# Recurrent neighbour aggregation moved from a full-float matmul to a scaled f32r-plus-fp16 split, with matching rescaling of the aggregates and fused weights

A Trainium2 kernel in raw Bass, reviewed for correctness before it was run.

## The reference

~~~python
import numpy as np
import jax
import jax.numpy as jnp
def _softmax(x, axis=-1):
    return jax.nn.softmax(x, axis=axis)
def _gelu(x):
    return jax.nn.gelu(x, approximate=True)
def _silu(x):
    return jax.nn.silu(x)
def _sigmoid(x):
    return jax.nn.sigmoid(x)
def _layernorm(x, axis=-1, eps=1e-05):
    m = jnp.mean(x, axis=axis, keepdims=True)
    v = jnp.var(x, axis=axis, keepdims=True)
    return (x - m) / jnp.sqrt(v + eps)
def _scatter_add(tgt, idx, src, axis=0):
    return tgt.at[idx].add(src)
def _segment_sum(src, seg, n):
    return jax.ops.segment_sum(src, seg, n)
kernel_name = 'mk_adj_resnorm_d2_adj_r2_7dd7e8'
def setup_inputs(seed: int=0):
    np.random.seed(seed)
    _w = jnp.asarray
    def _rec_inputs():
        import jax
        import jax.numpy as jnp
        _gk = jax.random.key(seed)
        x = -8.015e-05 + 0.9999 * jax.random.normal(jax.random.fold_in(_gk, 1), (64, 128, 128), jnp.float32)
        _w = (1.0 + jnp.arange(128, dtype=jnp.float32)) ** (-0.5)
        _w = _w / _w.mean()
        _pij = jnp.clip(0.0625 * _w[:, None] * _w[None, :], 0.0, 1.0)
        _a = jax.random.uniform(jax.random.fold_in(_gk, 2), (64, 128, 128)) < _pij
        _a = jnp.logical_or(_a, jnp.swapaxes(_a, -1, -2))
        _a = jnp.logical_or(_a, jnp.eye(128, dtype=bool))
        _af = _a.astype(jnp.float32)
        _af = _af * jax.random.uniform(jax.random.fold_in(_gk, 3), (64, 128, 128), jnp.float32, 0.05, 0.999837)
        adj = _af
        _nm = jnp.ones((64, 128), dtype=bool)
        nodemask = jnp.where(_nm, 1.0, 0.0).astype(jnp.float32)
        return (x, adj, nodemask)
    x, adj, nodemask = _rec_inputs()
    def _L0_gnn_setup():
        import jax, jax.numpy as jnp
        import numpy as np
        GROUPS = [list(range(25)), [0, 1, 2, 3, 4, 5, 6, 7, 8], [0, 9, 10, 11, 12, 13, 14], [6, 7, 8, 12, 13, 14], [3, 4, 5, 9, 10, 11]]
        B, N, D_IN, D_HID = (4096, 25, 128, 256)
        def _graph_conv(x, adj, W, b):
            n = adj.shape[-1]
            A = adj + jnp.eye(n, dtype=adj.dtype)
            deg = jnp.sum(A, axis=-1)
            deg_safe = jnp.where(deg == 0, 1.0, deg)
            dinv = jnp.where(deg == 0, 0.0, deg_safe ** (-0.5))
            norm_adj = dinv[:, :, None] * A * dinv[:, None, :]
            support = jnp.einsum('bnd,de->bne', x, W)
            out = jnp.einsum('bnm,bme->bne', norm_adj, support) + b
            return jax.nn.relu(out)
        key = jax.random.key(seed)
        ks = jax.random.split(key, 7)
        s1 = float(np.sqrt(6.0 / (D_IN + D_HID)))
        s2 = float(np.sqrt(6.0 / (D_HID + D_IN)))
        return {'x': jax.random.normal(ks[0], (B, N, D_IN), dtype=jnp.float32), 'adj': jax.random.uniform(ks[1], (B, N, N), dtype=jnp.float32), 'W1': jax.random.uniform(ks[2], (5, D_IN, D_HID), jnp.float32, -s1, s1), 'b1': jnp.zeros((5, D_HID), dtype=jnp.float32), 'W2': jax.random.uniform(ks[3], (5, D_HID, D_IN), jnp.float32, -s2, s2), 'b2': jnp.zeros((5, D_IN), dtype=jnp.float32), 'fusion_w': jnp.ones((5,), dtype=jnp.float32)}
    _L0_gnn_all = _L0_gnn_setup()
    _L0_gnn_in = {k: v for k, v in _L0_gnn_all.items() if k in ('W1', 'b1', 'W2', 'b2', 'fusion_w')}
    del _L0_gnn_all
    def _L1_gnn_setup():
        import jax, jax.numpy as jnp
        import numpy as np
        B, N, D, C, L = (64, 256, 128, 128, 5)
        EDGE_P = 0.02
        def _gru_cell(m, h, w_ih, w_hh, b_ih, b_hh):
            gi = m @ w_ih.T + b_ih
            gh = h @ w_hh.T + b_hh
            i_r, i_z, i_n = jnp.split(gi, 3, axis=-1)
            h_r, h_z, h_n = jnp.split(gh, 3, axis=-1)
            r = jax.nn.sigmoid(i_r + h_r)
            z = jax.nn.sigmoid(i_z + h_z)
            n = jnp.tanh(i_n + r * h_n)
            return (1.0 - z) * n + z * h
        key = jax.random.key(seed)
        ks = jax.random.split(key, 8)
        x = jax.random.normal(ks[0], (B, N, D), dtype=jnp.float32)
        adj = (jax.random.uniform(ks[1], (B, N, N)) < EDGE_P).astype(jnp.float32)
        mask = jnp.ones((B, N), dtype=jnp.float32)
        s = 1.0 / np.sqrt(C).astype(np.float32)
        weight = jax.random.uniform(ks[2], (L, C, C), minval=-s, maxval=s, dtype=jnp.float32)
        w_ih = jax.random.uniform(ks[3], (3 * C, C), minval=-s, maxval=s, dtype=jnp.float32)
        w_hh = jax.random.uniform(ks[4], (3 * C, C), minval=-s, maxval=s, dtype=jnp.float32)
        b_ih = jax.random.uniform(ks[5], (3 * C,), minval=-s, maxval=s, dtype=jnp.float32)
        b_hh = jax.random.uniform(ks[6], (3 * C,), minval=-s, maxval=s, dtype=jnp.float32)
        return dict(x=x, adj=adj, mask=mask, weight=weight, w_ih=w_ih, w_hh=w_hh, b_ih=b_ih, b_hh=b_hh)
    _L1_gnn_all = _L1_gnn_setup()
    _L1_gnn_in = {k: v for k, v in _L1_gnn_all.items() if k in ('weight', 'w_ih', 'w_hh', 'b_ih', 'b_hh')}
    del _L1_gnn_all
    return {'x': x, 'adj': adj, 'nodemask': nodemask, 'L0_gnn_W1': _L0_gnn_in['W1'], 'L0_gnn_b1': _L0_gnn_in['b1'], 'L0_gnn_W2': _L0_gnn_in['W2'], 'L0_gnn_b2': _L0_gnn_in['b2'], 'L0_gnn_fusion_w': _L0_gnn_in['fusion_w'], 'L1_gnn_weight': _L1_gnn_in['weight'], 'L1_gnn_w_ih': _L1_gnn_in['w_ih'], 'L1_gnn_w_hh': _L1_gnn_in['w_hh'], 'L1_gnn_b_ih': _L1_gnn_in['b_ih'], 'L1_gnn_b_hh': _L1_gnn_in['b_hh']}
def reference(x, adj, nodemask, L0_gnn_W1, L0_gnn_b1, L0_gnn_W2, L0_gnn_b2, L0_gnn_fusion_w, L1_gnn_weight, L1_gnn_w_ih, L1_gnn_w_hh, L1_gnn_b_ih, L1_gnn_b_hh):
    import jax
    import jax.numpy as jnp
    def _L0_gnn_ref(x, adj, W1, b1, W2, b2, fusion_w):
        import jax, jax.numpy as jnp
        import numpy as np
        GROUPS = [list(range(25)), [0, 1, 2, 3, 4, 5, 6, 7, 8], [0, 9, 10, 11, 12, 13, 14], [6, 7, 8, 12, 13, 14], [3, 4, 5, 9, 10, 11]]
        B, N, D_IN, D_HID = (4096, 25, 128, 256)
        def _graph_conv(x, adj, W, b):
            n = adj.shape[-1]
            A = adj + jnp.eye(n, dtype=adj.dtype)
            deg = jnp.sum(A, axis=-1)
            deg_safe = jnp.where(deg == 0, 1.0, deg)
            dinv = jnp.where(deg == 0, 0.0, deg_safe ** (-0.5))
            norm_adj = dinv[:, :, None] * A * dinv[:, None, :]
            support = jnp.einsum('bnd,de->bne', x, W)
            out = jnp.einsum('bnm,bme->bne', norm_adj, support) + b
            return jax.nn.relu(out)
        norm_w = jax.nn.softmax(fusion_w)
        fused = jnp.zeros_like(x)
        for g, idx_list in enumerate(GROUPS):
            idx = jnp.asarray(idx_list)
            x_g = x[:, idx, :]
            adj_g = adj[:, idx][:, :, idx]
            h = _graph_conv(x_g, adj_g, W1[g], b1[g])
            out_g = _graph_conv(h, adj_g, W2[g], b2[g])
            fused = fused.at[:, idx, :].add(norm_w[g] * out_g)
        return fused
    def _L1_gnn_ref(x, adj, mask, weight, w_ih, w_hh, b_ih, b_hh):
        import jax, jax.numpy as jnp
        import numpy as np
        B, N, D, C, L = (64, 256, 128, 128, 5)
        EDGE_P = 0.02
        def _gru_cell(m, h, w_ih, w_hh, b_ih, b_hh):
            gi = m @ w_ih.T + b_ih
            gh = h @ w_hh.T + b_hh
            i_r, i_z, i_n = jnp.split(gi, 3, axis=-1)
            h_r, h_z, h_n = jnp.split(gh, 3, axis=-1)
            r = jax.nn.sigmoid(i_r + h_r)
            z = jax.nn.sigmoid(i_z + h_z)
            n = jnp.tanh(i_n + r * h_n)
            return (1.0 - z) * n + z * h
        A = (adj != 0).astype(x.dtype)
        h = x
        for l in range(weight.shape[0]):
            m = jnp.einsum('bnd,de->bne', h, weight[l])
            agg = jnp.einsum('bij,bid->bjd', A, m)
            h = _gru_cell(agg, h, w_ih, w_hh, b_ih, b_hh)
        return h * mask[..., None]
    x = _layernorm(x + _L0_gnn_ref(x, adj, L0_gnn_W1, L0_gnn_b1, L0_gnn_W2, L0_gnn_b2, L0_gnn_fusion_w), axis=-1)
    x = _layernorm(x + _L1_gnn_ref(x, adj, nodemask, L1_gnn_weight, L1_gnn_w_ih, L1_gnn_w_hh, L1_gnn_b_ih, L1_gnn_b_hh), axis=-1)
    return x
_drawn_inputs = setup_inputs
def setup_inputs(seed=0):
    import zlib
    import numpy as np
    out = dict(_drawn_inputs(seed))
    spreads = {'L0_gnn_b1': (0.0, 0.1), 'L0_gnn_b2': (0.0, 0.1), 'L0_gnn_fusion_w': (1.0, 0.2)}
    factors = {}
    for name, (base, spread) in spreads.items():
        noise = np.random.default_rng([zlib.crc32(name.encode()), seed]).standard_normal(out[name].shape)
        drawn = base * np.exp(spread * noise) if base else spread * noise
        out[name] = jnp.asarray(drawn.astype(out[name].dtype))
    for name, factor in factors.items():
        out[name] = (out[name] * factor).astype(out[name].dtype)
    return out
~~~

## The kernel before

This version passed the check below.

Parts that the change does not touch are left out, as marked.

~~~python
import concourse.bass as bass
from concourse import mybir
from contextlib import ExitStack
B, N, D = 64, 128, 128
GROUPS = [list(range(25)), [0, 1, 2, 3, 4, 5, 6, 7, 8], [0, 9, 10, 11, 12, 13, 14],
          [6, 7, 8, 12, 13, 14], [3, 4, 5, 9, 10, 11]]
NG = len(GROUPS)
FN = 25
NP = 32
PACK = 128 // NP
HID = 256
HC = HID // 128
LAYERS = 5
GATES = 3 * D
EPS = 1e-5
CB = 16
CHUNKS = B // CB
SB = 4
SLOTS = CB // SB
COLS = SB * N
WINDOWS = LAYERS * SLOTS * CHUNKS
PER = LAYERS * SLOTS
TILES = [(0, 4, b) for b in range(0, CB, 4)] + [(1, 8, 0), (1, 8, 8)] + [(g, 16, 0) for g in (2, 3, 4)]
NT = len(TILES)
ROWS = [len(GROUPS[g]) * k for g, k, _ in TILES]
TA = [t for t in range(NT) if TILES[t][0] == 0]
TB = [t for t in range(NT) if TILES[t][0] != 0]
OFF = {}
# ... lines 29 to 33 left out
COLS_A, COLS_B = sum(ROWS[t] for t in TA), sum(ROWS[t] for t in TB)
def runs(nodes):
# ... lines 36 to 41 left out
    return [tuple(r) for r in out]
def visit_of(k):
    return (k // PER) * SLOTS + k % SLOTS
def layer_of(k):
# ... lines 46 to 54 left out
        self.feed = self.out == "step" or self.enter is not None
        self.left = visit_of(k - 2) if self.out == "leave" else None
        self.turned = None if self.out != "step" else (k - 2) // PER * (PER - SLOTS) + (k - 2) % PER
class Plan:
    Y, HA, HB, SA, SB, OA, OB, GATHER, BACK, REST = 3, 4, 5, 6, 7, 7, 8, 9, 10, (12, 13)
    ROWS = 17
    DEGREES, POWER, SCALED, SPREAD = 8, 10, 11, 12
    ONES = {2: 0, 5: 1, 11: 2, 13: 3}
    STATS1 = {11: 0, 14: 1, 15: 2, 16: 3}
    APPLY1 = {12: [(0, 0)], 13: [(0, 1)], 15: [(1, 0)], 16: [(1, 1), (2, 0)], 17: [(2, 1), (3, 0)], 18: [(3, 1)]}
    STATS2 = {3: 0, 4: 1, 6: 2, 7: 3}
    APPLY2 = {4: [(0, 0)], 5: [(0, 1)], 6: [(1, 0)], 7: [(1, 1)], 9: [(2, 0), (2, 1)], 10: [(3, 0)], 11: [(3, 1)]}
HALVES = (range(SB // 2), range(SB // 2, SB))
EVERY = range(SB)
def made(k):
    return k + 2 if k % PER == SLOTS - 1 else k if k % PER == SLOTS else k + 1
def first_window(visit):
    return visit // SLOTS * PER + visit % SLOTS
def coming_in(k):
    return ALL_WINDOWS[k].enter if 2 <= k < WINDOWS else None
def next_chunk(w):
    return w.sg + 1 if w.sg + 1 < CHUNKS else None
def stats1(w):
    c = next_chunk(w)
    return None if c is None or w.i not in Plan.STATS1 else c * SLOTS + Plan.STATS1[w.i]
def apply1(w):
    c = w.sg if w.i < 2 else w.sg + 1
    return [] if c == 0 or c >= CHUNKS else [(c * SLOTS + j, HALVES[h]) for j, h in Plan.APPLY1.get(w.i, [])]
def stats2(w):
    return None if w.sg == 0 or w.i not in Plan.STATS2 else (w.sg - 1) * SLOTS + Plan.STATS2[w.i]
def apply2(w):
    return [] if w.sg == 0 else [((w.sg - 1) * SLOTS + j, HALVES[h]) for j, h in Plan.APPLY2.get(w.i, [])]
ALL_WINDOWS = [Window(k) for k in range(WINDOWS)]
def build(nc, x, adj, nodemask, W1, b1, W2, b2, fusion_w, weight, w_ih, w_hh, b_ih, b_hh, out):
    f32, f32r = mybir.dt.float32, mybir.dt.float32r
    ALU, ACT, AX = mybir.AluOpType, mybir.ActivationFunctionType, mybir.AxisListType
    ctx = ExitStack()
    with ctx:
        ctx.enter_context(nc.allow_non_contiguous_dma(reason="small rows of the adjacency"))
        def sb(name, shape, dt=f32):
            return ctx.enter_context(nc.sbuf_tensor(name, shape, dt))
        def sem(name):
            return ctx.enter_context(nc.semaphore(name))
        xn = sb("xn", [128, B, D])
        an = sb("an", [128, B + 1, N], f32r)
        raw = sb("raw", [128, CB, N])
        hT = sb("hT", [128, SLOTS, COLS])
        hhi = sb("hhi", [128, SLOTS, COLS], f32r)
        hlo = sb("hlo", [128, SLOTS, COLS], f32r)
        nat = sb("nat", [128, SB, D])
        er = sb("er", [128, 2, 2, SB, D], f32r)
        ghi = sb("ghi", [128, 2, COLS], f32r)
        glo = sb("glo", [128, 2, COLS], f32r)
        rg = sb("rg", [128, 2, COLS])
        zg = sb("zg", [128, 2, COLS])
        cg = sb("cg", [128, 2, COLS])
        ng = sb("ng", [128, 2, COLS])
        dg = sb("dg", [128, 2, COLS])
        wh = sb("wh", [128, 2, GATES], f32r)
        wf = sb("wf", [128, LAYERS, 2, GATES], f32r)
        ident = sb("ident", [128, 128])
        w1 = sb("w1", [128, NG, HID])
# ... lines 117 to 162 left out
        P = [ctx.enter_context(nc.psum_tensor(f"p{i}", [128, 512], f32)) for i in range(5)]
        PGL = ctx.enter_context(nc.psum_tensor("pgl", [128, 2 * 512], f32))
        P += [PGL[:, 0:512], PGL[:, 512:1024]]
        P.append(ctx.enter_context(nc.psum_tensor("p7", [128, 512], f32)))
        PR, PH, PZ, PI, PT, PG, PL, PM = P
        both = PGL[:].rearrange("p (q o n) -> p q o n", q=SB, o=2)
        SUMS, STATE = both[:, :, 0, :], both[:, :, 1, :]
        def by_graph(ap):
            return ap.rearrange("p (q n) -> p q n", q=SB)
        WF_BANKS = (3, 4, 6, 0, 3)
        ALONE = dict(adj=(P[0], P[2]), y=(P[5], P[4]), ha=(P[0], P[2]), hb=(P[5], P[3]), s=(P[4], P[1], P[0]),
                     o=(P[2], P[5]))
        BACK0 = (P[4], P[1], P[7], P[2])
        SHARED = dict(adj=(PL, PM), y=(PL, PM), ha=(PL, PM), hb=(PL, PM), s=(PL, PM, PL), o=(PM, PL), f=PM)
# ... lines 177 to 180 left out
        BI = NG * HC + NG
# ... lines 182 to 190 left out
        ident_ok, ac_zero, dve_c, pool_c, exp_ok = map(sem, ("ident_ok", "ac_zero", "dve_c", "pool_c", "exp_ok"))
        prep_t, prep_a, prep_f, prep_hi, prep_lo, fw_ok, b_ok = map(sem, (
            "prep_t", "prep_a", "prep_f", "prep_hi", "prep_lo", "fw_ok", "b_ok"))
        prep_c, deg_ok, pow_ok, am_ok, bda_ok, bdb_ok = map(sem, ("prep_c", "deg_ok", "pow_ok", "am_ok", "bda_ok", "bdb_ok"))
        t_ps, y_ps, h_ps, s_ps, o_ps, f_ps = map(sem, ("t_ps", "y_ps", "h_ps", "s_ps", "o_ps", "f_ps"))
        na_ok, nb_ok, ya_ok, yb_ok, ha_ok, hb0_ok, hb1_ok, sa_ok, sb_ok, oa_ok, ob_ok, x_ok, a_ok = map(sem, (
            "na_ok", "nb_ok", "ya_ok", "yb_ok", "ha_ok", "hb0_ok", "hb1_ok", "sa_ok", "sb_ok", "oa_ok", "ob_ok", "x_ok", "a_ok"))
        r_ps, i_ps, z_ps, T_ps, X_ps, F_ps, G_ps = map(sem, ("r_ps", "i_ps", "z_ps", "T_ps", "X_ps", "F_ps", "G_ps"))
        r_ok, z_ok, n_ok, t1_ok, c_ok, d_ok, e_ok, h_ok = map(sem, ("r_ok", "z_ok", "n_ok", "t1_ok", "c_ok", "d_ok", "e_ok", "h_ok"))
        hi_ok, lo_ok, nat_ok, ghi_ok, glo_ok = map(sem, ("hi_ok", "lo_ok", "nat_ok", "ghi_ok", "glo_ok"))
        bn1, ln1_st, ln1_rs, ln1_ok, sum_ok, bn2, ln2_st, ln2_rs, ln2_ok, out_ok = map(sem, (
            "bn1", "ln1_st", "ln1_rs", "ln1_ok", "sum_ok", "bn2", "ln2_st", "ln2_rs", "ln2_ok", "out_ok"))
        ehi_ok, ehi_act, elo_ok, raw_in = sem("ehi_ok"), sem("ehi_act"), sem("elo_ok"), sem("raw_in")
        gathered, dev1, dev2, ln1_dve, ln1_pool, hT_ok, ln2_dve = map(sem, (
            "gathered", "dev1", "dev2", "ln1_dve", "ln1_pool", "hT_ok", "ln2_dve"))
        eps_ok, sd_ok = sem("eps_ok"), sem("sd_ok")
        inv_ok, last_rs, ln2_pool = sem("inv_ok"), sem("last_rs"), sem("ln2_pool")
        block = ctx.enter_context(nc.Block())
        def tile_rows(dram, c, t):
            g, k, b0 = TILES[t]
            for i, v, n in runs(GROUPS[g]):
                yield i * k, n * k, dram[c * CB + b0:c * CB + b0 + k, v:v + n, :].rearrange("k n d -> n k d")
        def load_adj_rows(eng, c, tiles, done):
            for t in tiles:
                for r0, n, src in tile_rows(adj, c, t):
# ... lines 216 to 237 left out
        SP_ADJ, ACT_ADJ, POOL_ADJ = TB[0:2] + TB[3:4] + TA[0:1], TB[2:3] + TA[1:2], TB[4:5] + TA[2:4]
        SP_ADJ1, POOL_ADJ1 = TA, TB
        XT_SP, XT_POOL = TB[0:3], TB[3:5]
# ... lines 241 to 253 left out
        ADDS = 5
# ... lines 255 to 303 left out
        def _(pool):
# ... lines 305 to 320 left out
            def spread(c):
                pool.wait_ge(am_ok, c + 1)
                if c:
# ... lines 324 to 326 left out
                    nc.gpsimd.tensor_tensor(d, a_t.unsqueeze(3).to_broadcast([ROWS[0], 4, FN, 4]),
                                            ksel[4][0:ROWS[0], :].unsqueeze(1).unsqueeze(1).to_broadcast([ROWS[0], 4, FN, 4]),
                                            ALU.mult).then_inc(bda_ok, 1)
                for t0, nt, pieces in ((4, 2, [(0, 0, 1, 9)]), (6, 1, [(0, 0, 1, 1), (1, 9, 1, 6)]),
                                       (7, 1, [(0, 6, 2, 3)]), (8, 1, [(0, 3, 2, 3)])):
# ... lines 332 to 355 left out
            def low_rows(k):
                visit = ALL_WINDOWS[k].enter
                half = 2 * (visit // SLOTS - 1) + visit % 2 + 1
                pool.wait_ge(ehi_ok if visit % SLOTS < 2 else ehi_act, half)
                pool.wait_ge(G_ps, k + 1)
                nc.gpsimd.tensor_tensor(er[:, visit % 2, 1], xn[:, visit * SB:(visit + 1) * SB, :], er[:, visit % 2, 0],
                                        ALU.subtract).then_inc(elo_ok, 1)
            def norm1(visit):
                o = visit % SLOTS
# ... lines 365 to 369 left out
            def deviation(ag, rs, nm, done, visit):
                nc.gpsimd.tensor_scalar(rs, ag[:, :, 1], EPS, 1.0, ALU.add, ALU.mult).then_inc(done, 1)
                nc.gpsimd.tensor_scalar(nm, ag[:, :, 0], -1.0, 0.0, ALU.mult, ALU.add).then_inc(done, 1)
                pool.wait_ge(done, 3 * visit + 1)
                nc.gpsimd.tensor_tensor(rs, rs, minus_half[:, 0:SB], ALU.pow).then_inc(done, 1)
# ... lines 375 to 400 left out
            for w in ALL_WINDOWS:
# ... lines 402 to 408 left out
                pool.wait_ge(n_ok, w.k + 1)
                nc.gpsimd.tensor_tensor(dg[:, w.k % 2, :], hT[:, w.slot, :], ng[:, w.k % 2, :], ALU.subtract).then_inc(d_ok, 1)
                if w.k == 0:
                    deviation1(3)
# ... lines 413 to 433 left out
            last.then_inc(ln2_pool, 1)
        @block.scalar
        def _(act):
            act.dma_start(wir, w_ih.rearrange("(c e) d -> e c d", c=3)).then_inc(wir_in, 16)
            act.wait_ge(ac_zero, 1)
            load_adj_rows(act, 0, ACT_ADJ, ac_act_in)
            act.dma_start(wl, weight.rearrange("l c e -> c l e")).then_inc(wl_in, 16)
            act.dma_start(whr, w_hh.rearrange("(c e) d -> e c d", c=3)).then_inc(whr_in, 16)
            def load_rows(r0, src):
                act.dma_start(rows[r0:r0 + src.shape[0], :], src).then_inc(w_in, 16)
            def high_weights(l):
                act.wait_ge(prep_f, l + 1)
                nc.scalar.copy(wf[:, l, 0, :], P[WF_BANKS[l]][:, 0:GATES]).then_inc(prep_hi, 1)
                if l >= 2:
                    nc.scalar.copy(kept[:, l - 2, :], P[WF_BANKS[l]][:, 0:GATES]).then_inc(kept_ok, 1)
            def adjacency(c):
                act.wait_ge(t_ps, 2 * c + 1)
                bank = banks(c)["adj"][0]
                for t in TA:
                    r, o = ROWS[t], OFF[t]
                    nc.scalar.activation(na[0:r, o:o + r], bank[0:r, o:o + r], ACT.Identity,
                                         scale=dinv[0:r, c, t:t + 1]).then_inc(na_ok, 1)
            def neighbours(c):
                act.wait_ge(y_ps, 2 * c + 1)
                nc.scalar.copy(ya[:], banks(c)["y"][0][:, 0:COLS_A]).then_inc(ya_ok, 1)
            def hidden_a(c):
                for h in range(HC):
# ... lines 461 to 468 left out
            def second_a(c):
                act.wait_ge(s_ps, 3 * c + 1)
                if c == 1:
                    act.wait_ge(prep_lo, 6)
                nc.scalar.copy(s2[0:ROWS[0], 0:4, :],
                               banks(c)["s"][0][0:ROWS[0], :].rearrange("p (t d) -> p t d", t=4)).then_inc(sa_ok, 1)
            def output_a(c):
                act.wait_ge(o_ps, 2 * c + 1)
                nc.scalar.activation(fused[:].rearrange("p (t k n) -> p t k n", k=PACK, n=NP)[:, :, :, 0:FN],
                                     banks(c)["o"][0][:, 0:COLS_A].rearrange("p (t n k) -> p t k n", t=4, n=FN),
                                     ACT.Relu, bias=fb2[:, 0:1], scale=fw[:, 0:1]).then_inc(oa_ok, 1)
            def output_b(c):
                act.wait_ge(o_ps, 2 * c + 2)
                for g in range(1, NG):
                    a, b = group_cols(g)
                    nc.scalar.activation(part[:, a:b], banks(c)["o"][1][:, a:b], ACT.Relu, bias=fb2[:, g:g + 1],
                                         scale=fw[:, g:g + 1]).then_inc(ob_ok, 1)
            def norm1(visit, some=EVERY):
                o = visit % SLOTS
# ... lines 488 to 507 left out
            act.wait_ge(prep_t, 1)
            nc.scalar.copy(wit, P[0][:, 0:GATES]).then_inc(wit_ok, 1)
            act.wait_ge(prep_t, 2)
            nc.scalar.copy(wlt[:, 0:4, :], P[2][:].rearrange("p (l d) -> p l d", l=4))
            nc.scalar.copy(wlt[:, 4, :], P[3][:, GATES:512]).then_inc(wlt_ok, 1)
            act.dma_start(w1[:], W1.rearrange("g d h -> d g h")).then_inc(w1_in, 16)
            high_weights(0)
# ... lines 515 to 521 left out
            act.wait_ge(prep_t, 4)
            nc.scalar.copy(biasc[:], P[3][:, 128:128 + NG * HC + NG + 6]).then_inc(prep_a, 1)
            act.wait_ge(prep_t, 3)
            nc.scalar.copy(wh[:, 0, :], P[1][:, 0:GATES]).then_inc(prep_hi, 1)
            act.wait_ge(prep_a, 1)
            hidden_a(0)
# ... lines 528 to 534 left out
            high_weights(4)
            nc.scalar.copy(maskc[:], P[3][:, GATES:GATES + B]).then_inc(prep_a, 1)
            def high_state(visit, bank):
                if visit < SLOTS:
                    act.wait_ge(X_ps, visit + 1)
                    nc.scalar.copy(hhi[:, visit % SLOTS, :], bank[:]).then_inc(hi_ok, 1)
                else:
                    act.wait_ge(glo_ok, first_window(visit) + 1)
                    nc.scalar.copy(by_graph(hhi[:, visit % SLOTS, :]), STATE).then_inc(hi_ok, 1)
            def state(visit, bank):
                if visit < SLOTS:
                    act.wait_ge(lo_ok, visit + 1)
                    nc.scalar.copy(hT[:, visit % SLOTS, :], bank[:]).then_inc(hT_ok, 1)
                else:
                    act.wait_ge(lo_ok, first_window(visit) + 1)
                    nc.scalar.copy(by_graph(hT[:, visit % SLOTS, :]), STATE).then_inc(hT_ok, 1)
            def high_rows(visit):
                act.wait_ge(ln1_ok, visit + 1)
                nc.scalar.copy(er[:, visit % 2, 0], xn[:, visit * SB:(visit + 1) * SB, :]).then_inc(ehi_act, 1)
            def aggregated(m, bank):
                act.wait_ge(G_ps, m + 1)
                if coming_in(m - 2) is None:
                    nc.scalar.copy(ghi[:, m % 2, :], bank[:]).then_inc(ghi_ok, 1)
                else:
                    nc.scalar.copy(by_graph(ghi[:, m % 2, :]), SUMS).then_inc(ghi_ok, 1)
            norm1(0, HALVES[0])
            high_state(0, PL)
            norm1(1, HALVES[0])
            aggregated(0, PG)
            state(0, PL)
            high_state(1, PM)
            for w in ALL_WINDOWS:
                k, s, p = w.k, w.slot, w.k % 2
                c = next_chunk(w)
                if c is not None:
                    if w.i == Plan.Y:
                        adjacency(c)
# ... lines 572 to 579 left out
                        output_a(c)
                    if w.i == Plan.OB:
                        output_b(c)
                if k == 2:
                    high_state(3, PL)
                if coming_in(k - 1) is not None:
                    high_state(coming_in(k - 1), None)
                    if coming_in(k - 1) % SLOTS < 2:
                        high_rows(coming_in(k - 1) + 2)
                    state(coming_in(k - 1), None)
                if w.out == "step":
                    act.wait_ge(T_ps, w.turned + 1)
                    nc.scalar.copy(nat[:], PT[:].rearrange("p (b d) -> p b d", b=SB)).then_inc(nat_ok, 1)
                if k == 1:
                    high_state(2, PL)
                act.wait_ge(r_ps, k + 1)
                nc.scalar.activation(rg[:, p, :], PR[:], ACT.Sigmoid, bias=gb[:, 0:1]).then_inc(r_ok, 1)
                for visit, some in apply1(w):
                    norm1(visit, some)
                for visit, some in apply2(w):
                    norm2(visit, some)
                if k == 0:
                    state(1, PM)
                    norm1(2, HALVES[0])
                if k in (1, 2):
# ... lines 605 to 620 left out
                if w.turn == "step":
                    act.wait_ge(h_ok, k)
                    nc.scalar.copy(hhi[:, w.prev, :], hT[:, w.prev, :]).then_inc(hi_ok, 1)
            final = B // SB - 1
            norm2(final - 3)
# ... lines 626 to 635 left out
        def _(dve):
            link = counter(dve, dve_c)
            TT, TS, STT = nc.vector.tensor_tensor, nc.vector.tensor_scalar, nc.vector.scalar_tensor_tensor
# ... lines 639 to 651 left out
            def degrees(c):
# ... lines 653 to 665 left out
                TT(flat, ac[:, c].rearrange("p t m -> p (t m)"), member[:].rearrange("p t m -> p (t m)"),
                   ALU.mult).then_inc(prep_c, 1)
                dve.wait_ge(prep_c, 5 * c - (c > 0) + 1)
                TT(flat, flat, unit[:].rearrange("p t m -> p (t m)"), ALU.add).then_inc(prep_c, 1)
                dve.wait_ge(prep_c, 5 * c - (c > 0) + 2)
                nc.vector.reduce_sum(deg[:], am[:], AX.X).then_inc(prep_c, 1)
                dve.wait_ge(prep_c, 5 * c - (c > 0) + 3)
                STT(safe[:], deg[:], 0.0, deg[:], ALU.is_equal, ALU.add).then_inc(deg_ok, 1)
                TS(zero[:], deg[:], 0.0, None, ALU.not_equal).then_inc(prep_c, 1)
            def scaled(c):
                dve.wait_ge(pow_ok, c + 2)
                dve.wait_ge(prep_c, 5 * c - (c > 0) + 4)
                TT(dinv[:, c, :], dinv[:, c, :], zero[:], ALU.mult).then_inc(prep_c, 1)
                dve.wait_ge(prep_c, 5 * c - (c > 0) + 5)
                TT(am[:], am[:], dinv[:, c, :].unsqueeze(2).to_broadcast(am[:].shape), ALU.mult).then_inc(am_ok, 1)
            def scaled_part(tiles):
                part_ = slice(tiles[0], tiles[-1] + 1)
                dve.wait_ge(pow_ok, 1 if tiles is TB else 2)
                dve.wait_ge(prep_c, 4)
                link(TT(dinv[:, 0, part_], dinv[:, 0, part_], zero[:, part_], ALU.mult))
                if tiles is TB:
                    TT(am[:, part_, :], am[:, part_, :], dinv[:, 0, part_].unsqueeze(2).to_broadcast(am[:, part_, :].shape),
                       ALU.mult).then_inc(am_ok, 1)
            def spread(t):
                k, r, o = TILES[t][1], ROWS[t], OFF[t]
                STT(bda[0:r, o:o + r].rearrange("p (m k) -> p m k", k=k),
                    am[0:r, t, :].unsqueeze(2).to_broadcast([r, FN, k]), dinv[0:r, 0, t:t + 1],
                    ksel[k][0:r, :].unsqueeze(1).to_broadcast([r, FN, k]), ALU.mult, ALU.mult).then_inc(bda_ok, 1)
            def adjacency(c):
                dve.wait_ge(t_ps, 2 * c + 2)
                for t in TB:
                    r, o = ROWS[t], OFF[t]
                    TS(nb[0:r, o:o + r], banks(c)["adj"][1][0:r, o:o + r], dinv[0:r, c, t:t + 1], None,
                       ALU.mult).then_inc(nb_ok, 1)
            def neighbours(c):
                dve.wait_ge(y_ps, 2 * c + 2)
# ... lines 702 to 716 left out
            def gather(c):
                dve.wait_ge(oa_ok, c + 1)
                for g, done, (into, these) in gather_parts():
                    dve.wait_ge(ob_ok, (NG - 1) * c + g)
                    if done:
                        dve.wait_ge(gathered, ADDS * c + done)
                    TT(into, into, these, ALU.add).then_inc(gathered, 1)
            def add_visit(visit):
                dve.wait_ge(x0_in[visit // 2], 16)
                dve.wait_ge(f0_ps, visit + 1)
                xv = xn[0:FN, visit * SB:(visit + 1) * SB, :].rearrange("p b d -> p (b d)")
                TT(xv, xv, BACK0[visit][0:FN, :], ALU.add).then_inc(x0_ok, 1)
            def ones(visit):
                dve.wait_ge(a0_in[visit // 2], 16)
                ab = an[:, visit * SB:(visit + 1) * SB, :]
                TS(ab, raw[:, visit * SB:(visit + 1) * SB, :], 0.0, 0.0, ALU.is_equal, ALU.is_equal).then_inc(a0_ok, 1)
            def add(c, first, some=range(PACK)):
# ... lines 734 to 737 left out
                for q in some:
                    rows_q = banks(c)["f"][q * NP:q * NP + FN, :].rearrange("p (t d) -> p t d", d=D)
                    TT(xc[:, lo:hi, q, :], xc[:, lo:hi, q, :], rows_q[:, lo:hi, :], ALU.add).then_inc(x_ok, 1)
            def norm1(visit):
                o = visit % SLOTS
                if visit < SLOTS:
                    dve.wait_ge(x0_ok, visit + 1)
                else:
                    dve.wait_ge(x_ok, 2 * PACK * (visit // SLOTS - 1) + (PACK if visit % SLOTS == 0 else 2 * PACK))
                for q in EVERY:
                    last = nc.vector.bn_stats(st1[:, o, q, :], xn[:, visit * SB + q, :])
                last.then_inc(bn1, 1)
                dve.wait_ge(bn1, visit + 1)
                for q in EVERY:
                    last = nc.vector.bn_aggr(ag1[:, o, q, :], st1[:, o, q, :])
                last.then_inc(ln1_st, 1)
            def low_weights(l):
                if l < 2:
                    dve.wait_ge(prep_hi, l + 1)
                    product = P[WF_BANKS[l]][:, 0:GATES]
                else:
                    dve.wait_ge(prep_hi, l + 2)
                    dve.wait_ge(kept_ok, l - 1)
                    product = kept[:, l - 2, :]
                TT(wf[:, l, 1, :], product, wf[:, l, 0, :], ALU.subtract).then_inc(prep_lo, 1)
            def half_norm1(visit, some):
                o = visit % SLOTS
                dve.wait_ge(ln1_rs, visit + 1)
                for q in some:
                    xq = xn[:, visit * SB + q, :]
                    last = TS(xq, xq, rs1[:, o, q:q + 1], nm1[:, o, q:q + 1], ALU.mult, ALU.add)
                last.then_inc(ln1_dve, 1)
            def lo_state(m, source=None):
                dve.wait_ge(hi_ok, made(m))
                TT(hlo[:, m % SLOTS, :], hT[:, m % SLOTS, :] if source is None else source[:], hhi[:, m % SLOTS, :],
                   ALU.subtract).then_inc(lo_ok, 1)
            def lo_neighbours(m, bank):
                dve.wait_ge(ghi_ok, m + 1)
                if coming_in(m - 2) is None:
                    TT(glo[:, m % 2, :], bank[:], ghi[:, m % 2, :], ALU.subtract).then_inc(glo_ok, 1)
                else:
                    TT(by_graph(glo[:, m % 2, :]), SUMS, by_graph(ghi[:, m % 2, :]), ALU.subtract).then_inc(glo_ok, 1)
            def lo_entering(m):
                dve.wait_ge(hi_ok, made(m))
                TT(by_graph(hlo[:, m % SLOTS, :]), STATE, by_graph(hhi[:, m % SLOTS, :]), ALU.subtract).then_inc(lo_ok, 1)
            def high_rows(visit):
                dve.wait_ge(ln1_ok, visit + 1)
                dve.wait_ge(G_ps, first_window(visit) - 2)
                nc.vector.tensor_copy(er[:, visit % 2, 0], xn[:, visit * SB:(visit + 1) * SB, :]).then_inc(ehi_ok, 1)
            def end_step(k, s):
                p = (k - 1) % 2
                dve.wait_ge(d_ok, k)
                TT(dg[:, p, :], zg[:, p, :], dg[:, p, :], ALU.mult).then_inc(e_ok, 1)
                dve.wait_ge(e_ok, k)
                TT(hT[:, s, :], ng[:, p, :], dg[:, p, :], ALU.add).then_inc(h_ok, 1)
            def leave(visit, bank):
                dve.wait_ge(F_ps, visit + 1)
# ... lines 795 to 817 left out
            neighbours(0)
            dve.wait_ge(prep_hi, 3)
            TT(wh[:, 1, :], P[1][:, 0:GATES], wh[:, 0, :], ALU.subtract).then_inc(prep_lo, 1)
            dve.wait_ge(fw_in, 16)
            link(nc.vector.tensor_reduce(fmx[:], fw[:], AX.X, ALU.max, negate=True))
# ... lines 823 to 829 left out
            TT(gb[:], biasc[:, BI:BI + 2], biasc[:, BI + 3:BI + 5], ALU.add)
            TT(fb2[:], biasc[:, NG * HC:BI], fw[:], ALU.mult).then_inc(b_ok, 1)
            second_b1(0)
            second_b2(0)
# ... lines 834 to 849 left out
            for w in ALL_WINDOWS:
# ... lines 851 to 868 left out
                if coming_in(k - 1) is not None:
                    lo_entering(k + 1)
                if w.out == "leave":
                    leave(w.left, PT)
                if stats1(w) is not None:
                    norm1(stats1(w))
                if stats2(w) is not None:
                    norm2(stats2(w))
                if w.sg + 2 < CHUNKS and w.i == Plan.DEGREES:
                    degrees(w.sg + 2)
                if k and ALL_WINDOWS[k - 1].turn == "step":
                    lo_state(k + 2)
                dve.wait_ge(r_ok, k + 1)
                STT(cg[:, p, :], PH[:], bhn, rg[:, p, :], ALU.add, ALU.mult).then_inc(t1_ok, 1)
                dve.wait_ge(i_ps, k + 1)
                dve.wait_ge(t1_ok, k + 1)
                TT(cg[:, p, :], cg[:, p, :], PI[:], ALU.add).then_inc(c_ok, 1)
                if w.turn:
                    end_step(k, w.prev)
                if k == 0:
                    lo_neighbours(1, PT)
                    norm1(3)
                if k == 1:
                    lo_neighbours(2, PG)
                    scaled(1)
# ... lines 894 to 915 left out
            dve.wait_ge(inv_ok, 1)
            STT(nm2[:, o, :], ag2[:, o, :, 0], -1.0, rs2[:, o, :], ALU.mult, ALU.mult).then_inc(last_rs, 1)
            dve.wait_ge(last_rs, 1)
            for q in HALVES[1]:
# ... lines 920 to 923 left out
        def _(pe):
            MM, TR = nc.tensor.matmul, nc.tensor.transpose
            pe.wait_ge(ident_ok, 1)
            def fused_weights(l):
                MM(P[WF_BANKS[l]][:, 0:GATES], wlt[:, l, :], wit, start=True, stop=True).then_inc(prep_f, 1)
            def turn_adjacency(c, t):
                half, bd, bank = (0, bda, banks(c)["adj"][0]) if t in TA else (1, bdb, banks(c)["adj"][1])
# ... lines 931 to 959 left out
            def neighbours(c):
# ... lines 961 to 963 left out
                for half, nn, bank, ready in ((TA, na, banks(c)["y"][0], na_ok), (TB, nb, banks(c)["y"][1], nb_ok)):
                    if c == 0 and half is TB:
                        pe.wait_ge(xt_in, 16 * n_runs(XT_SP))
                        pe.wait_ge(xt_pool_in, 16 * n_runs(XT_POOL))
                        pe.wait_ge(prep_lo, 2)
                    if c:
                        pe.wait_ge(ready, len(half) * (c + 1))
# ... lines 971 to 976 left out
            def hidden_a(c):
# ... lines 978 to 980 left out
                for h in range(HC):
                    MM(banks(c)["ha"][h][:, 0:COLS_A], w1[:, 0, h * 128:(h + 1) * 128], ya[:], start=True, stop=True).then_inc(h_ps, 1)
            def hidden_b(c):
                pe.wait_ge(yb_ok, c + 1)
# ... lines 985 to 1045 left out
            for l in range(4):
                TR(P[2][:, l * 128:(l + 1) * 128], wl[:, l, :], ident[:])
            TR(P[3][:, GATES:512], wl[:, 4, :], ident[:]).then_inc(prep_t, 1)
            pe.wait_ge(wit_ok, 1)
            pe.wait_ge(wlt_ok, 1)
# ... lines 1051 to 1067 left out
            second_a(0)
            pe.wait_ge(prep_lo, 3)
            second_b1(0)
            second_b2(0)
# ... lines 1072 to 1084 left out
            def turn(bank, src):
                for q in range(SB):
                    last = TR(bank[:, q * 128:(q + 1) * 128], src(q), ident[:])
                return last
            def aggregate(m, bank, src):
                b = visit_of(m) * SB
                for q in range(SB):
                    last = MM(bank[:, q * N:(q + 1) * N], src(q), an[:, b + q, :].bitcast(f32), start=True, stop=True)
                last.then_inc(G_ps, 1)
            def enter_and_aggregate(k):
                visit = ALL_WINDOWS[k].enter
                for q in range(SB):
                    b = visit * SB + q
                    moving = an[:, b:B + 1:B - b, :]
                    MM(both[:, q], er[:, visit % 2, 0, q, :], moving, start=True, stop=False)
                    last = MM(both[:, q], er[:, visit % 2, 1, q, :], moving, start=False, stop=True)
                last.then_inc(G_ps, 1)
            def product(bank, w, g, xhi, xlo, start, stop):
                cols = slice(g * D, (g + 1) * D)
                MM(bank[:], w[:, 0, cols], xhi, start=start, stop=False)
                MM(bank[:], w[:, 0, cols], xlo, start=False, stop=False)
                return MM(bank[:], w[:, 1, cols], xhi, start=False, stop=stop)
            def entering(visit):
                return lambda q: xn[:, visit * SB + q, :]
            def enter(visit, bank):
                pe.wait_ge(ln1_ok, visit + 1)
                if visit in (1, 2, 3):
                    pe.wait_ge(ln1_pool, visit)
                if visit == 0:
                    pe.wait_ge(ln1_dve, 1)
                turn(bank, entering(visit)).then_inc(X_ps, 1)
            pe.wait_ge(kept_ok, 1)
            enter(0, PL)
            pe.wait_ge(a0_ok, 1)
            aggregate(0, PG, entering(0))
            for w in ALL_WINDOWS:
# ... lines 1121 to 1123 left out
                if w.i % SLOTS == 0 and 2 <= w.l and w.sg == 0:
                    pe.wait_ge(prep_lo, w.l + 2)
                if k == 0:
                    pe.wait_ge(kept_ok, 3)
                    pe.wait_ge(x0_ok, SLOTS)
                    gates = ((PR, 0), (PH, 2), (PZ, 1))
# ... lines 1130 to 1165 left out
                if k == 3:
                    pe.wait_ge(glo_ok, 4)
                if w.out:
                    pe.wait_ge(h_ok, k - 1)
                    if k >= 3 and layer_of(k - 3) == LAYERS - 1:
                        pe.wait_ge(sum_ok, visit_of(k - 3) + 1)
                    turn(PT, lambda q: hT[:, w.old, q * 128:(q + 1) * 128]).then_inc(T_ps if w.out == "step" else F_ps, 1)
                if c is not None and w.i == Plan.Y:
                    neighbours(c)
                pe.wait_ge(ghi_ok, k + 1)
                pe.wait_ge(glo_ok, k + 1)
                xhi, xlo = ghi[:, k % 2, :], glo[:, k % 2, :]
                wl_now = wf[:, w.l]
                product(PR, wl_now, 0, xhi, xlo, False, True).then_inc(r_ps, 1)
                if k:
                    pe.wait_ge(c_ok, k)
                product(PI, wl_now, 2, xhi, xlo, True, True).then_inc(i_ps, 1)
                product(PZ, wl_now, 1, xhi, xlo, False, True).then_inc(z_ps, 1)
                if k == 0:
                    pe.wait_ge(a0_ok, 2)
                    aggregate(1, PT, entering(1))
                if k == 1:
                    pe.wait_ge(glo_ok, 1)
                    pe.wait_ge(a_ok, 1)
                    aggregate(2, PG, entering(2))
                if k == 2:
                    pe.wait_ge(nat_ok, 1)
                    pe.wait_ge(a_ok, 2)
                    aggregate(3, PT, entering(3))
                if w.feed and k >= 2:
                    pe.wait_ge(glo_ok, 3 if k == 2 else k + 2)
                    if coming_in(k - 1) is not None:
                        pe.wait_ge(lo_ok, k + 2)
                        pe.wait_ge(hT_ok, coming_in(k - 1) + 1)
                    if w.enter is not None:
                        pe.wait_ge(a_ok, w.enter - 1)
                        pe.wait_ge(elo_ok, w.enter - SLOTS + 1)
                        pe.wait_ge(ob_ok, (NG - 1) * (w.enter // SLOTS + 1))
                        pe.wait_ge(hT_ok, w.enter)
                        enter_and_aggregate(k)
                    else:
                        pe.wait_ge(nat_ok, w.turned + 1)
                        aggregate(k + 2, PG, lambda q: nat[:, q, :])
                if c is not None and w.i == Plan.Y - 1:
                    pe.wait_ge(hT_ok, SLOTS * c)
                    pe.wait_ge(lo_ok, k + 2)
                    if c > 1:
                        pe.wait_ge(x_ok, 2 * PACK * (c - 1))
                    adjacency(c)
            for k, bank in ((WINDOWS - 2, PT), (WINDOWS - 1, PL)):
                pe.wait_ge(h_ok, k + 1)
                if bank is PT:
                    pe.wait_ge(sum_ok, visit_of(k - 1) + 1)
                turn(bank, lambda q: hT[:, k % SLOTS, q * 128:(q + 1) * 128]).then_inc(F_ps, 1)
_INS = ["x", "adj", "nodemask", "L0_gnn_W1", "L0_gnn_b1", "L0_gnn_W2", "L0_gnn_b2", "L0_gnn_fusion_w",
        "L1_gnn_weight", "L1_gnn_w_ih", "L1_gnn_w_hh", "L1_gnn_b_ih", "L1_gnn_b_hh"]
def kernel(**inputs):
# ... lines 1223 to 1228 left out
    for name in _INS:
        a = _np.ascontiguousarray(inputs[name])
        arrays[f"in_{name}_dram"] = a
        args.append(nc.dram_tensor(f"in_{name}_dram", a.shape, _mybir.dt.from_np(a.dtype), kind="ExternalInput").ap())
    args.append(nc.dram_tensor("out_0_dram", (B, N, D), _mybir.dt.float32, kind="ExternalOutput").ap())
# ... lines 1234 to 1237 left out
~~~

## The change

The step aggregation multiplied a float32 transposed state by the 0/1 adjacency in float32. The new version splits the state, scaled by 4096, into an f32r high part `nhi` (ScalarE) and an fp16 remainder `nlo` (VectorE). It accumulates two cheaper matmuls, the second reading the adjacency as bf16 through the upper half of each word. The fused weights carry 1/4096, and aggregates from unscaled sources are multiplied by 4096 on evacuation, so the gate pre-activations are unchanged.

~~~diff
--- before.py
+++ after.py
@@ -63,8 +63,10 @@
     STATS1 = {11: 0, 14: 1, 15: 2, 16: 3}
     APPLY1 = {12: [(0, 0)], 13: [(0, 1)], 15: [(1, 0)], 16: [(1, 1), (2, 0)], 17: [(2, 1), (3, 0)], 18: [(3, 1)]}
     STATS2 = {3: 0, 4: 1, 6: 2, 7: 3}
     APPLY2 = {4: [(0, 0)], 5: [(0, 1)], 6: [(1, 0)], 7: [(1, 1)], 9: [(2, 0), (2, 1)], 10: [(3, 0)], 11: [(3, 1)]}
+SCALE = 4096.0
+WEIGHT = 1.0 / SCALE
 HALVES = (range(SB // 2), range(SB // 2, SB))
 EVERY = range(SB)
 def made(k):
     return k + 2 if k % PER == SLOTS - 1 else k if k % PER == SLOTS else k + 1
@@ -85,9 +87,9 @@
 def apply2(w):
     return [] if w.sg == 0 else [((w.sg - 1) * SLOTS + j, HALVES[h]) for j, h in Plan.APPLY2.get(w.i, [])]
 ALL_WINDOWS = [Window(k) for k in range(WINDOWS)]
 def build(nc, x, adj, nodemask, W1, b1, W2, b2, fusion_w, weight, w_ih, w_hh, b_ih, b_hh, out):
-    f32, f32r = mybir.dt.float32, mybir.dt.float32r
+    f32, f32r, f16, bf16 = mybir.dt.float32, mybir.dt.float32r, mybir.dt.float16, mybir.dt.bfloat16
     ALU, ACT, AX = mybir.AluOpType, mybir.ActivationFunctionType, mybir.AxisListType
     ctx = ExitStack()
     with ctx:
         ctx.enter_context(nc.allow_non_contiguous_dma(reason="small rows of the adjacency"))
@@ -100,9 +102,10 @@
         raw = sb("raw", [128, CB, N])
         hT = sb("hT", [128, SLOTS, COLS])
         hhi = sb("hhi", [128, SLOTS, COLS], f32r)
         hlo = sb("hlo", [128, SLOTS, COLS], f32r)
-        nat = sb("nat", [128, SB, D])
+        nhi = sb("nhi", [128, SB, D], f32r)
+        nlo = sb("nlo", [128, SB, D], f16)
         er = sb("er", [128, 2, 2, SB, D], f32r)
         ghi = sb("ghi", [128, 2, COLS], f32r)
         glo = sb("glo", [128, 2, COLS], f32r)
         rg = sb("rg", [128, 2, COLS])
@@ -199,8 +202,9 @@
         r_ok, z_ok, n_ok, t1_ok, c_ok, d_ok, e_ok, h_ok = map(sem, ("r_ok", "z_ok", "n_ok", "t1_ok", "c_ok", "d_ok", "e_ok", "h_ok"))
         hi_ok, lo_ok, nat_ok, ghi_ok, glo_ok = map(sem, ("hi_ok", "lo_ok", "nat_ok", "ghi_ok", "glo_ok"))
         bn1, ln1_st, ln1_rs, ln1_ok, sum_ok, bn2, ln2_st, ln2_rs, ln2_ok, out_ok = map(sem, (
             "bn1", "ln1_st", "ln1_rs", "ln1_ok", "sum_ok", "bn2", "ln2_st", "ln2_rs", "ln2_ok", "out_ok"))
+        nlo_ok = sem("nlo_ok")
         ehi_ok, ehi_act, elo_ok, raw_in = sem("ehi_ok"), sem("ehi_act"), sem("elo_ok"), sem("raw_in")
         gathered, dev1, dev2, ln1_dve, ln1_pool, hT_ok, ln2_dve = map(sem, (
             "gathered", "dev1", "dev2", "ln1_dve", "ln1_pool", "hT_ok", "ln2_dve"))
         eps_ok, sd_ok = sem("eps_ok"), sem("sd_ok")
@@ -442,11 +446,11 @@
             def load_rows(r0, src):
                 act.dma_start(rows[r0:r0 + src.shape[0], :], src).then_inc(w_in, 16)
             def high_weights(l):
                 act.wait_ge(prep_f, l + 1)
-                nc.scalar.copy(wf[:, l, 0, :], P[WF_BANKS[l]][:, 0:GATES]).then_inc(prep_hi, 1)
+                nc.scalar.activation(wf[:, l, 0, :], P[WF_BANKS[l]][:, 0:GATES], ACT.Copy, scale=WEIGHT).then_inc(prep_hi, 1)
                 if l >= 2:
-                    nc.scalar.copy(kept[:, l - 2, :], P[WF_BANKS[l]][:, 0:GATES]).then_inc(kept_ok, 1)
+                    nc.scalar.activation(kept[:, l - 2, :], P[WF_BANKS[l]][:, 0:GATES], ACT.Copy, scale=WEIGHT).then_inc(kept_ok, 1)
             def adjacency(c):
                 act.wait_ge(t_ps, 2 * c + 1)
                 bank = banks(c)["adj"][0]
                 for t in TA:
@@ -552,12 +556,14 @@
                 act.wait_ge(ln1_ok, visit + 1)
                 nc.scalar.copy(er[:, visit % 2, 0], xn[:, visit * SB:(visit + 1) * SB, :]).then_inc(ehi_act, 1)
             def aggregated(m, bank):
                 act.wait_ge(G_ps, m + 1)
-                if coming_in(m - 2) is None:
+                if coming_in(m - 2) is not None:
+                    nc.scalar.activation(by_graph(ghi[:, m % 2, :]), SUMS, ACT.Copy, scale=SCALE).then_inc(ghi_ok, 1)
+                elif m < SLOTS:
+                    nc.scalar.activation(ghi[:, m % 2, :], bank[:], ACT.Copy, scale=SCALE).then_inc(ghi_ok, 1)
+                else:
                     nc.scalar.copy(ghi[:, m % 2, :], bank[:]).then_inc(ghi_ok, 1)
-                else:
-                    nc.scalar.copy(by_graph(ghi[:, m % 2, :]), SUMS).then_inc(ghi_ok, 1)
             norm1(0, HALVES[0])
             high_state(0, PL)
             norm1(1, HALVES[0])
             aggregated(0, PG)
@@ -588,9 +594,10 @@
                         high_rows(coming_in(k - 1) + 2)
                     state(coming_in(k - 1), None)
                 if w.out == "step":
                     act.wait_ge(T_ps, w.turned + 1)
-                    nc.scalar.copy(nat[:], PT[:].rearrange("p (b d) -> p b d", b=SB)).then_inc(nat_ok, 1)
+                    nc.scalar.activation(nhi[:], PT[:].rearrange("p (b d) -> p b d", b=SB), ACT.Copy,
+                                         scale=SCALE).then_inc(nat_ok, 1)
                 if k == 1:
                     high_state(2, PL)
                 act.wait_ge(r_ps, k + 1)
                 nc.scalar.activation(rg[:, p, :], PR[:], ACT.Sigmoid, bias=gb[:, 0:1]).then_inc(r_ok, 1)
@@ -753,14 +760,14 @@
                 last.then_inc(ln1_st, 1)
             def low_weights(l):
                 if l < 2:
                     dve.wait_ge(prep_hi, l + 1)
-                    product = P[WF_BANKS[l]][:, 0:GATES]
+                    STT(wf[:, l, 1, :], P[WF_BANKS[l]][:, 0:GATES], WEIGHT, wf[:, l, 0, :], ALU.mult,
+                        ALU.subtract).then_inc(prep_lo, 1)
                 else:
                     dve.wait_ge(prep_hi, l + 2)
                     dve.wait_ge(kept_ok, l - 1)
-                    product = kept[:, l - 2, :]
-                TT(wf[:, l, 1, :], product, wf[:, l, 0, :], ALU.subtract).then_inc(prep_lo, 1)
+                    TT(wf[:, l, 1, :], kept[:, l - 2, :], wf[:, l, 0, :], ALU.subtract).then_inc(prep_lo, 1)
             def half_norm1(visit, some):
                 o = visit % SLOTS
                 dve.wait_ge(ln1_rs, visit + 1)
                 for q in some:
@@ -772,12 +779,15 @@
                 TT(hlo[:, m % SLOTS, :], hT[:, m % SLOTS, :] if source is None else source[:], hhi[:, m % SLOTS, :],
                    ALU.subtract).then_inc(lo_ok, 1)
             def lo_neighbours(m, bank):
                 dve.wait_ge(ghi_ok, m + 1)
-                if coming_in(m - 2) is None:
+                if coming_in(m - 2) is not None:
+                    STT(by_graph(glo[:, m % 2, :]), SUMS, SCALE, by_graph(ghi[:, m % 2, :]), ALU.mult,
+                        ALU.subtract).then_inc(glo_ok, 1)
+                elif m < SLOTS:
+                    STT(glo[:, m % 2, :], bank[:], SCALE, ghi[:, m % 2, :], ALU.mult, ALU.subtract).then_inc(glo_ok, 1)
+                else:
                     TT(glo[:, m % 2, :], bank[:], ghi[:, m % 2, :], ALU.subtract).then_inc(glo_ok, 1)
-                else:
-                    TT(by_graph(glo[:, m % 2, :]), SUMS, by_graph(ghi[:, m % 2, :]), ALU.subtract).then_inc(glo_ok, 1)
             def lo_entering(m):
                 dve.wait_ge(hi_ok, made(m))
                 TT(by_graph(hlo[:, m % SLOTS, :]), STATE, by_graph(hhi[:, m % SLOTS, :]), ALU.subtract).then_inc(lo_ok, 1)
             def high_rows(visit):
@@ -877,8 +887,12 @@
                 if w.sg + 2 < CHUNKS and w.i == Plan.DEGREES:
                     degrees(w.sg + 2)
                 if k and ALL_WINDOWS[k - 1].turn == "step":
                     lo_state(k + 2)
+                if w.out == "step":
+                    dve.wait_ge(nat_ok, w.turned + 1)
+                    STT(nlo[:], PT[:].rearrange("p (b d) -> p b d", b=SB), SCALE, nhi[:], ALU.mult,
+                        ALU.subtract).then_inc(nlo_ok, 1)
                 dve.wait_ge(r_ok, k + 1)
                 STT(cg[:, p, :], PH[:], bhn, rg[:, p, :], ALU.add, ALU.mult).then_inc(t1_ok, 1)
                 dve.wait_ge(i_ps, k + 1)
                 dve.wait_ge(t1_ok, k + 1)
@@ -1103,8 +1117,15 @@
                 cols = slice(g * D, (g + 1) * D)
                 MM(bank[:], w[:, 0, cols], xhi, start=start, stop=False)
                 MM(bank[:], w[:, 0, cols], xlo, start=False, stop=False)
                 return MM(bank[:], w[:, 1, cols], xhi, start=False, stop=stop)
+            def aggregate_rows(m, bank):
+                b = visit_of(m) * SB
+                edges = an[:].rearrange("p b n -> p (b n)").bitcast(bf16).rearrange("p (b n o) -> p b n o", b=B + 1, o=2)
+                for q in range(SB):
+                    MM(bank[:, q * N:(q + 1) * N], nhi[:, q, :], an[:, b + q, :], start=True, stop=False)
+                    last = MM(bank[:, q * N:(q + 1) * N], nlo[:, q, :], edges[:, b + q, :, 1], start=False, stop=True)
+                last.then_inc(G_ps, 1)
             def entering(visit):
                 return lambda q: xn[:, visit * SB + q, :]
             def enter(visit, bank):
                 pe.wait_ge(ln1_ok, visit + 1)
@@ -1204,9 +1225,10 @@
                         pe.wait_ge(hT_ok, w.enter)
                         enter_and_aggregate(k)
                     else:
                         pe.wait_ge(nat_ok, w.turned + 1)
-                        aggregate(k + 2, PG, lambda q: nat[:, q, :])
+                        pe.wait_ge(nlo_ok, w.turned + 1)
+                        aggregate_rows(k + 2, PG)
                 if c is not None and w.i == Plan.Y - 1:
                     pe.wait_ge(hT_ok, SLOTS * c)
                     pe.wait_ge(lo_ok, k + 2)
                     if c > 1:
~~~

## The check

The check is the build for the chip, then a run in the instruction-level simulator with its race detector on. The run must end, and the outputs must be finite and agree with the reference within bounds. The ways it can end:

A. it passes
B. a data race: two accesses to the same memory (SBUF, PSUM or DRAM) that nothing orders, a PSUM bank conflict among them
C. a semaphore race: a wait that different increments can meet, or an increment or clear that is not ordered with a wait and can change what the wait sees
D. deadlock or hang: instructions wait on each other for ever, whether the build finds the cycle, the simulator stops, or the run times out
E. NaN or inf turns up in an output or on the way
F. wrong values: finite, but they differ from the reference by more than the check allows
G. a read of memory that was never written or still holds another tile's data, or an access out of bounds
H. the build refuses the kernel: no space, an operand or instruction that the hardware rules do not allow, or a check of the builder such as low-precision accumulation
I. the chip stops the program with an error

## The review, before the run

**PSUM bank `PT`, the riskiest object.** `PT` had one reader per step turn: ScalarE's copy, signalled by `nat_ok`. It now has a second, the VectorE `STT(nlo[:], PT[:]..., SCALE, nhi[:], ...)`, which starts after `nat_ok` and signals `nlo_ok`. Every later writer of `PT` must therefore be ordered after this VectorE read, as by a wait for `nlo_ok`.

- Ordinary steps are safe. `out == "step"` sets `feed` with no `enter`, so PE waits `nlo_ok >= w.turned + 1` before `aggregate_rows`. The next `turn(PT, ...)` follows in PE order.
- Window k = 2 is different. It is the first step window, with `turned` = (2-2)//20*16 + 0 = 0.
  - PE runs `turn(PT)` and the PR, PI and PZ products, then `pe.wait_ge(nat_ok, 1)`, `pe.wait_ge(a_ok, 2)` and `aggregate(3, PT, entering(3))`.
  - That last call overwrites all 512 columns of `PT`. The wait `nlo_ok >= 1` comes only afterwards, in the `w.feed` branch.
  - VectorE is released by the same `nat_ok` = 1 that releases PE. Its read of `PT` and PE's write are siblings.

Other waits that might close this were checked:
- `ghi_ok >= 3` is ScalarE's aggregate 2.
- `glo_ok >= 3` is `lo_neighbours(2, PG)`, run by VectorE in window 1.
- `c_ok >= 2` is VectorE's window 1 add.
- The waits at the loop top precede the turn, so they cannot follow a read that depends on it.
- `a_ok >= 2` marks the adjacency of visit 3. VectorE's `ones` signals `a0_ok`, so `a_ok` most likely comes from GpSimd. It would help only if its second increment followed VectorE's window 2 work, which is unlikely for an operand needed here. Those lines are not shown.

The likely timing favours the read: one ScalarE and one VectorE pass against nine 512-column matmuls. No visible semaphore enforces that. The Trainium skill's PSUM page says TensorE writes and VectorE reads of one bank and quadrant must be guarded by a semaphore.

**`nlo` and `nhi` reuse.** The next ScalarE write of `nhi` waits `T_ps`. That turn follows PE's previous aggregation and its `nlo_ok` wait. The next `nlo` write waits `nat_ok`, which follows the same chain. Safe.

**Counts.** There is one `nlo_ok` increment per step window, and `turned` numbers them 0, 1, 2, … with 16 per chunk. The last step windows are k = 76 and 77, feeding m = 78 and 79. Counts match.

**Deadlock.** VectorE already waited `r_ok >= k + 1`, which ScalarE issues after `nat_ok`, so its new wait adds no dependence. PE's `nlo_ok` wait needs only VectorE's window preamble. Nothing visible there depends on a PE instruction after the aggregate.

**Scaling.** m = 0..3 and entering visits use unscaled sources and are multiplied by `SCALE` in both `aggregated` and `lo_neighbours`. Other m come from scaled `nhi`/`nlo`. High weights, `kept` and the low weights for l < 2 carry `WEIGHT`; for l >= 2 the low part uses the scaled `kept`. The `wh` products are untouched. Both factors are powers of two, so the scaling is consistent.

**Numerics.** State magnitudes of a few units become about 10^4. The f32r remainder is then far inside fp16 range, and the scaling keeps small remainders representable. An edge of 1.0 is 0x3F800000, whose upper half 0x3F80 is bf16 1.0, so index 1 is right.

**Shapes and space.** 65*128 words become 16640 bf16 values, viewed as (65, 128, 2), and each slice is [128, 128] with step 2. SBUF grows by 1 KiB per partition. The fp16-by-bf16 matmul, the size-changing bitcast and `Copy` with a scale carry a small build risk. `nhi` is written directly as f32r.

**Least trust:** `if k == 2: pe.wait_ge(nat_ok, 1)` before `aggregate(3, PT, ...)`, which orders PE only after ScalarE's read of `PT`.

Chances: A 13%, B 73%, C 1%, D 2%, E 1%, F 3%, G 1%, H 5%, I 1%.

Forecast: B

## The result

The version failed with a data race.

~~~text
PsumBankConflict: PSUM bank conflict (core 0): PE WRITE(p4) and the earlier DVE READ(p4) both use PSUM bank 4, partitions 0-31, and nothing orders them: the earlier instruction is DVE instruction #133 and engine PE is only synchronized with DVE instructions through #128. Two engines may not access one 2048-byte PSUM bank within the same 32-partition quadrant at the same time, reads included and whether or not their bytes overlap (here partitions 0-127 on DVE and 0-127 on PE): the bank is one single-ported RAM per partition and the hardware does not arbitrate. On trn2 the NEFF runs to completion and NRT reports TRAINIUM_NC_ERROR_TYPE_PSUM_COLLISION (NRT_EXEC_COMPLETED_WITH_ERR, code 1004), a colliding read can return corrupted data and a colliding Activation or DVE write is mostly dropped; measured for every pairing of a PE write, an Activation read or write and a DVE read or write in one block, clean across quadrants and across banks. Order the two with a semaphore wait, or put them on different banks. (neuron-cc's scheduler fences such pairs, in a pass concourse does not run; Tile serializes the accesses to each PSUM bank.)
Prior Instruction I-2250 : DVE TensorScalarPtr wait:S[nat_ok]>=1 out=[dt.float16@nlo_set:[[512, 128], [1, 512]]] in=[dt.float32@p4_set:[[512, 128], [1, 512]], 4096, dt.float32r@nhi_set:[[512, 128], [1, 512]]] op0=AluOpType.mult reverse0=False op1=AluOpType.subtract reverse1=False apply_transpose=False is_tensor_scalar_addr=False is_scalar_tensor_tensor=True is_tensor_tensor_scan=False negate_second_output=False  update:S[nlo_ok]++1
Current Instruction I-4241 :  PE Matmult wait:S[a_ok]>=2 out=[dt.float32@p4_set:[[512, 128], [1, 128]]] in=[dt.float32@an_set+1536:[[8320, 128], [1, 128]], dt.float32@xn_set+1536:[[8192, 128], [1, 128]]] start_tensor_calc=True stop_tensor_calc=True tile_size=(128, 128) tile_position=(0, 0) 
~~~

## The repair

A later version passed the same check. Against the failing version:

~~~diff
--- before.py
+++ after.py
@@ -1205,18 +1205,19 @@
                 if k == 0:
                     pe.wait_ge(a0_ok, 2)
                     aggregate(1, PT, entering(1))
                 if k == 1:
                     pe.wait_ge(glo_ok, 1)
                     pe.wait_ge(a_ok, 1)
                     aggregate(2, PG, entering(2))
                 if k == 2:
                     pe.wait_ge(nat_ok, 1)
+                    pe.wait_ge(nlo_ok, 1)
                     pe.wait_ge(a_ok, 2)
                     aggregate(3, PT, entering(3))
                 if w.feed and k >= 2:
                     pe.wait_ge(glo_ok, 3 if k == 2 else k + 2)
                     if coming_in(k - 1) is not None:
                         pe.wait_ge(lo_ok, k + 2)
                         pe.wait_ge(hT_ok, coming_in(k - 1) + 1)
                     if w.enter is not None:
                         pe.wait_ge(a_ok, w.enter - 1)
~~~

## Why

**The fault.** The change gave the turned state of a step window, held in `PT`, a second reader. `PT` is `P[4]`, the tensor `p4` of the message. Before the change, in the code shown, only ScalarE read that state, copying it into `nat` and signalling `nat_ok`. Now VectorE also reads it, in `STT(nlo[:], PT[:].rearrange("p (b d) -> p b d", b=SB), SCALE, nhi[:], ALU.mult,` and signals `nlo_ok`.

In the code shown, PE waits for `nat_ok` in two places. The feed branch was updated: `pe.wait_ge(nlo_ok, w.turned + 1)` stands before `aggregate_rows(k + 2, PG)`. The special case for window 2 was not:

- `pe.wait_ge(nat_ok, 1)`
- `pe.wait_ge(a_ok, 2)`
- `aggregate(3, PT, entering(3))`

That call writes all four 128-column parts of `PT`. In code order it stands before the feed branch, so the new `nlo_ok` wait comes too late for it.

**The order of events.** At k = 2, `w.turned` is (2 - 2) // 20 * 16 + (2 - 2) % 20 = 0. PE turns the old state into `PT`. ScalarE reads it and raises `nat_ok` to 1. That increment releases two instructions: the VectorE read of `PT` and, once `a_ok` reaches 2, PE's overwrite of `PT`. Neither waits for the other.

The message names this pair. The prior instruction waits `S[nat_ok]>=1`, reads `p4_set`, writes `nlo_set` as float16 and updates `nlo_ok`. The current one is a PE matmul with `wait:S[a_ok]>=2`. Its operands start at `an_set+1536` and `xn_set+1536`, and 1536 / 128 = 12 is the first graph of visit 3, so it is the q = 0 matmul of `aggregate(3, PT, entering(3))`.

The read is VectorE instruction #133, while PE had seen VectorE only through #128. So no earlier PE wait covered the read, and `a_ok` did not cover it either. Which source line #128 is cannot be fixed from the shown code.

The old kernel was safe here because `nat_ok` came from the only reader of the turned state. In window 3 the next reuse of the bank has its own guard, `pe.wait_ge(glo_ok, 4)`, since VectorE reads aggregate 3 from `PT`.

**The repair.** It is one line, `pe.wait_ge(nlo_ok, 1)`, placed before `aggregate(3, PT, entering(3))`. The VectorE `STT` of window 2 makes the first `nlo_ok` increment, so a value of 1 means that this read has completed. PE now starts the overwrite only afterwards, so the line cures the missing order and does not merely silence the checker.

It did not hang: the awaited `STT` itself waits for `nat_ok` = 1, which comes from a turn PE has already issued, and the repaired version ran to its end. At k = 2 the later `nlo_ok` wait in the feed branch becomes redundant. The repair changes nothing else, so the scaling, the fp16 remainder and the bf16 view of the edges passed as they were.

**Not settled.** The simulator saw the read as the earlier access, and the message reports a missing order. It does not show that the two accesses overlapped in time or that `nlo` held wrong data. What the failing version's outputs would have been is not shown.

## On a chip

Yes, if the two accesses overlap in time: the Trainium skill's PSUM page says a TensorE write meeting a VectorE read in one bank and quadrant raises `PSUM_COLLISION` (status 1004) and that colliding reads mostly get wrong data. The tool message names the same error and says that a colliding read can return corrupted data. If PE wrote first, `nlo` would be built from aggregate 3 in place of the turned state, which follows from the code. How often either would happen on a chip is not run.

## The review in hindsight

The forecast and the cause were both right. The deciding step was to require every later writer of `PT` to wait for the new reader and to look at window 2 apart from the ordinary steps. That search found that `aggregate(3, PT, entering(3))` stands before the feed branch that holds the `nlo_ok` wait.

It also saw that `nat_ok` releases the VectorE read and the PE write alike, and it closed `ghi_ok`, `glo_ok` and `c_ok` one by one. The one order it could not close from visible lines was `a_ok`, and it said so. The message settles that point, because the conflicting matmul itself carries the `a_ok` wait.

The timing remark, that the likely timing favours the read, is consistent with the message's "earlier DVE READ" and was rightly not taken as an order.

## What to carry to other kernels

When a change adds a second reader on another engine to a PSUM bank, list every access of that bank by other engines, reads included, and check that each one is ordered with the new read as well as with the old one. Pay special attention to start-up cases such as `if k == 2`, which borrow a bank outside the regular path and may stand in the code before the regular path's wait. Two instructions on different engines released by the same increment are not ordered by it, and the PSUM rule holds per bank and quadrant, reads included.
